# Recalibrated cost model and a second, due-time-driven list-scheduling pass in the kernel's own instruction scheduler

A Trainium2 kernel in Tile, reviewed for correctness before it was run.

## The reference

~~~python
import numpy as np
import jax
import jax.numpy as jnp
def _softmax(x, axis=-1):
    return jax.nn.softmax(x, axis=axis)
def _gelu(x):
    return jax.nn.gelu(x, approximate=True)
def _silu(x):
    return jax.nn.silu(x)
def _sigmoid(x):
    return jax.nn.sigmoid(x)
def _layernorm(x, axis=-1, eps=1e-05):
    m = jnp.mean(x, axis=axis, keepdims=True)
    v = jnp.var(x, axis=axis, keepdims=True)
    return (x - m) / jnp.sqrt(v + eps)
def _scatter_add(tgt, idx, src, axis=0):
    return tgt.at[idx].add(src)
def _segment_sum(src, seg, n):
    return jax.ops.segment_sum(src, seg, n)
kernel_name = 'mk_prb_d2_jaxref_r4_923ec0'
def setup_inputs(seed: int=0):
    np.random.seed(seed)
    _w = jnp.asarray
    def _L0_attn_setup():
        import jax, jax.numpy as jnp
        import numpy as np
        B, T, D, H = (2, 512, 512, 16)
        DH = D // H
        ROPE_BASE = 10000.0
        def _rope(x, cos, sin):
            x0 = x[..., 0::2]
            x1 = x[..., 1::2]
            r0 = cos * x0 - sin * x1
            r1 = sin * x0 + cos * x1
            return jnp.stack((r0, r1), axis=-1).reshape(x.shape)
        key = jax.random.key(seed)
        ks = jax.random.split(key, 5)
        s = D ** (-0.5)
        return {'X': jax.random.normal(ks[0], (B, T, D), dtype=jnp.float32), 'Wq': jax.random.normal(ks[1], (D, D), dtype=jnp.float32) * s, 'Wk': jax.random.normal(ks[2], (D, D), dtype=jnp.float32) * s, 'Wv': jax.random.normal(ks[3], (D, D), dtype=jnp.float32) * s, 'Wo': jax.random.normal(ks[4], (D, D), dtype=jnp.float32) * s}
    _L0_attn_in = _L0_attn_setup()
    def _L0_ffn_setup():
        import jax, jax.numpy as jnp
        import numpy as np
        DIM_IN = 512
        DIM_HIDDEN = 2048
        key = jax.random.key(seed)
        k_x, k_g, k_u, k_d = jax.random.split(key, 4)
        s_in = 1.0 / np.sqrt(DIM_IN)
        s_hid = 1.0 / np.sqrt(DIM_HIDDEN)
        x = jax.random.normal(k_x, (4, 512, DIM_IN), dtype=jnp.float32)
        w_gate = jax.random.uniform(k_g, (DIM_HIDDEN, DIM_IN), jnp.float32, -s_in, s_in)
        w_up = jax.random.uniform(k_u, (DIM_HIDDEN, DIM_IN), jnp.float32, -s_in, s_in)
        w_down = jax.random.uniform(k_d, (DIM_IN, DIM_HIDDEN), jnp.float32, -s_hid, s_hid)
        return {'x': x, 'w_gate': w_gate, 'w_up': w_up, 'w_down': w_down}
    _L0_ffn_in = _L0_ffn_setup()
    def _L1_attn_setup():
        import jax, jax.numpy as jnp
        import numpy as np
        D_MODEL = 512
        N_HEADS = 16
        HEAD_DIM = D_MODEL // N_HEADS
        BATCH = 2
        SEQ = 512
        def apply_rope(x):
            b, h, t, d = x.shape
            half = d // 2
            pos = jnp.arange(t, dtype=x.dtype)[:, None]
            inv_freq = 1.0 / 10000.0 ** (jnp.arange(half, dtype=x.dtype) / half)
            angles = pos * inv_freq[None, :]
            sin = jnp.sin(angles)[None, None]
            cos = jnp.cos(angles)[None, None]
            x1, x2 = (x[..., :half], x[..., half:])
            return jnp.concatenate([x1 * cos - x2 * sin, x1 * sin + x2 * cos], axis=-1)
        key = jax.random.key(seed)
        ks = jax.random.split(key, 5)
        scale = 1.0 / np.sqrt(D_MODEL)
        x = jax.random.normal(ks[0], (BATCH, SEQ, D_MODEL), dtype=jnp.float32)
        Wq = jax.random.normal(ks[1], (D_MODEL, D_MODEL), dtype=jnp.float32) * scale
        Wk = jax.random.normal(ks[2], (D_MODEL, D_MODEL), dtype=jnp.float32) * scale
        Wv = jax.random.normal(ks[3], (D_MODEL, D_MODEL), dtype=jnp.float32) * scale
        Wo = jax.random.normal(ks[4], (D_MODEL, D_MODEL), dtype=jnp.float32) * scale
        return {'x': x, 'Wq': Wq, 'Wk': Wk, 'Wv': Wv, 'Wo': Wo}
    _L1_attn_in = _L1_attn_setup()
    def _L1_ffn_setup():
        import jax, jax.numpy as jnp
        import numpy as np
        HIDDEN = 512
        INTER = 1408
        B, S = (2, 512)
        def _ternary(key, shape):
            return jax.random.randint(key, shape, -1, 2).astype(jnp.float32)
        key = jax.random.key(seed)
        ks = jax.random.split(key, 7)
        x = jax.random.normal(ks[0], (B, S, HIDDEN), dtype=jnp.float32)
        gate_w = _ternary(ks[1], (INTER, HIDDEN))
        up_w = _ternary(ks[2], (INTER, HIDDEN))
        down_w = _ternary(ks[3], (HIDDEN, INTER))
        gate_s = jax.random.uniform(ks[4], (INTER,), minval=0.01, maxval=0.1, dtype=jnp.float32)
        up_s = jax.random.uniform(ks[5], (INTER,), minval=0.01, maxval=0.1, dtype=jnp.float32)
        down_s = jax.random.uniform(ks[6], (HIDDEN,), minval=0.01, maxval=0.1, dtype=jnp.float32)
        return {'x': x, 'gate_w': gate_w, 'up_w': up_w, 'down_w': down_w, 'gate_s': gate_s, 'up_s': up_s, 'down_s': down_s}
    _L1_ffn_in = _L1_ffn_setup()
    _d = {'L0_attn_X': _L0_attn_in['X'], 'L0_attn_Wq': _L0_attn_in['Wq'], 'L0_attn_Wk': _L0_attn_in['Wk'], 'L0_attn_Wv': _L0_attn_in['Wv'], 'L0_attn_Wo': _L0_attn_in['Wo'], 'L0_ffn_w_gate': _L0_ffn_in['w_gate'], 'L0_ffn_w_up': _L0_ffn_in['w_up'], 'L0_ffn_w_down': _L0_ffn_in['w_down'], 'L1_attn_Wq': _L1_attn_in['Wq'], 'L1_attn_Wk': _L1_attn_in['Wk'], 'L1_attn_Wv': _L1_attn_in['Wv'], 'L1_attn_Wo': _L1_attn_in['Wo'], 'L1_ffn_gate_w': _L1_ffn_in['gate_w'], 'L1_ffn_up_w': _L1_ffn_in['up_w'], 'L1_ffn_down_w': _L1_ffn_in['down_w'], 'L1_ffn_gate_s': _L1_ffn_in['gate_s'], 'L1_ffn_up_s': _L1_ffn_in['up_s'], 'L1_ffn_down_s': _L1_ffn_in['down_s']}
    _x0 = _d['L0_attn_X']
    _d['L0_attn_X'] = jax.random.normal(jax.random.fold_in(jax.random.key(seed), 1), (2, 1024, 512), dtype=_x0.dtype)
    del _x0
    return _d
def reference(L0_attn_X, L0_attn_Wq, L0_attn_Wk, L0_attn_Wv, L0_attn_Wo, L0_ffn_w_gate, L0_ffn_w_up, L0_ffn_w_down, L1_attn_Wq, L1_attn_Wk, L1_attn_Wv, L1_attn_Wo, L1_ffn_gate_w, L1_ffn_up_w, L1_ffn_down_w, L1_ffn_gate_s, L1_ffn_up_s, L1_ffn_down_s):
    def _L0_attn_ref(X, Wq, Wk, Wv, Wo):
        import jax, jax.numpy as jnp
        import numpy as np
        B, T, D, H = (2, 512, 512, 16)
        DH = D // H
        ROPE_BASE = 10000.0
        def _rope(x, cos, sin):
            x0 = x[..., 0::2]
            x1 = x[..., 1::2]
            r0 = cos * x0 - sin * x1
            r1 = sin * x0 + cos * x1
            return jnp.stack((r0, r1), axis=-1).reshape(x.shape)
        b, t, d = X.shape
        Q = X @ Wq.T
        K = X @ Wk.T
        V = X @ Wv.T
        Qh = Q.reshape(b, t, H, DH).transpose(0, 2, 1, 3)
        Kh = K.reshape(b, t, H, DH).transpose(0, 2, 1, 3)
        Vh = V.reshape(b, t, H, DH).transpose(0, 2, 1, 3)
        theta = ROPE_BASE ** (-2.0 * jnp.arange(DH // 2, dtype=jnp.float32) / DH)
        angles = jnp.arange(t, dtype=jnp.float32)[:, None] * theta[None, :]
        cos = jnp.cos(angles).astype(X.dtype)
        sin = jnp.sin(angles).astype(X.dtype)
        Qr = _rope(Qh, cos, sin)
        Kr = _rope(Kh, cos, sin)
        scores = jnp.einsum('bhqd,bhkd->bhqk', Qr, Kr) * DH ** (-0.5)
        causal = jnp.triu(jnp.ones((t, t), dtype=bool), 1)
        scores = jnp.where(causal, jnp.finfo(scores.dtype).min, scores)
        pattern = jax.nn.softmax(scores, axis=-1)
        heads = jnp.einsum('bhqk,bhkd->bqhd', pattern, Vh).reshape(b, t, d)
        return heads @ Wo.T
    def _L0_ffn_ref(x, w_gate, w_up, w_down):
        import jax, jax.numpy as jnp
        import numpy as np
        DIM_IN = 512
        DIM_HIDDEN = 2048
        gate = jnp.einsum('bsd,hd->bsh', x, w_gate)
        up = jnp.einsum('bsd,hd->bsh', x, w_up)
        gated = jax.nn.silu(gate) * up
        return jnp.einsum('bsh,dh->bsd', gated, w_down)
    def _L1_attn_ref(x, Wq, Wk, Wv, Wo):
        import jax, jax.numpy as jnp
        import numpy as np
        D_MODEL = 512
        N_HEADS = 16
        HEAD_DIM = D_MODEL // N_HEADS
        BATCH = 2
        SEQ = 512
        def apply_rope(x):
            b, h, t, d = x.shape
            half = d // 2
            pos = jnp.arange(t, dtype=x.dtype)[:, None]
            inv_freq = 1.0 / 10000.0 ** (jnp.arange(half, dtype=x.dtype) / half)
            angles = pos * inv_freq[None, :]
            sin = jnp.sin(angles)[None, None]
            cos = jnp.cos(angles)[None, None]
            x1, x2 = (x[..., :half], x[..., half:])
            return jnp.concatenate([x1 * cos - x2 * sin, x1 * sin + x2 * cos], axis=-1)
        b, t, _ = x.shape
        def proj(W):
            y = jnp.einsum('btd,ed->bte', x, W)
            return y.reshape(b, t, N_HEADS, HEAD_DIM).transpose(0, 2, 1, 3)
        q = apply_rope(proj(Wq))
        k = apply_rope(proj(Wk))
        v = proj(Wv)
        scores = jnp.einsum('bhqd,bhkd->bhqk', q, k) / np.sqrt(HEAD_DIM)
        causal = jnp.tril(jnp.ones((t, t), dtype=bool))
        scores = jnp.where(causal[None, None], scores, -jnp.inf)
        attn = jax.nn.softmax(scores, axis=-1)
        out = jnp.einsum('bhqk,bhkd->bhqd', attn, v)
        out = out.transpose(0, 2, 1, 3).reshape(b, t, D_MODEL)
        return jnp.einsum('btd,ed->bte', out, Wo)
    def _L1_ffn_ref(x, gate_w, up_w, down_w, gate_s, up_s, down_s):
        import jax, jax.numpy as jnp
        import numpy as np
        HIDDEN = 512
        INTER = 1408
        B, S = (2, 512)
        def _ternary(key, shape):
            return jax.random.randint(key, shape, -1, 2).astype(jnp.float32)
        b, s, h = x.shape
        xf = x.reshape(b * s, h)
        g = jnp.einsum('th,ih->ti', xf, gate_w) * gate_s
        u = jnp.einsum('th,ih->ti', xf, up_w) * up_s
        hdn = jax.nn.silu(g) * u
        out = jnp.einsum('ti,hi->th', hdn, down_w) * down_s
        return out.reshape(b, s, -1)
    x = L0_attn_X
    xn = _layernorm(x, axis=-1)
    x = x + _L0_attn_ref(xn, L0_attn_Wq, L0_attn_Wk, L0_attn_Wv, L0_attn_Wo) + _L0_ffn_ref(xn, L0_ffn_w_gate, L0_ffn_w_up, L0_ffn_w_down)
    xn = _layernorm(x, axis=-1)
    x = x + _L1_attn_ref(xn, L1_attn_Wq, L1_attn_Wk, L1_attn_Wv, L1_attn_Wo) + _L1_ffn_ref(xn, L1_ffn_gate_w, L1_ffn_up_w, L1_ffn_down_w, L1_ffn_gate_s, L1_ffn_up_s, L1_ffn_down_s)
    return x
_drawn_inputs = setup_inputs
def setup_inputs(seed=0):
    import zlib
    import numpy as np
    out = dict(_drawn_inputs(seed))
    spreads = {}
    factors = {}
    for name, (base, spread) in spreads.items():
        noise = np.random.default_rng([zlib.crc32(name.encode()), seed]).standard_normal(out[name].shape)
        drawn = base * np.exp(spread * noise) if base else spread * noise
        out[name] = jnp.asarray(drawn.astype(out[name].dtype))
    for name, factor in factors.items():
        out[name] = (out[name] * factor).astype(out[name].dtype)
    return out
~~~

## The kernel before

This version passed the check below.

Parts that the change does not touch are left out, as marked.

~~~python
import re
from contextlib import ExitStack
import numpy as np
import concourse.bass as bass
import concourse.tile as tile
from concourse import mybir
from concourse.masks import make_identity
from concourse._compat import with_exitstack
F32 = mybir.dt.float32
AF = mybir.ActivationFunctionType
ALU = mybir.AluOpType
AX = mybir.AxisListType
PSUM = bass.MemoryType.PSUM
DRAM = bass.MemoryType.DRAM
P = 128
B, T, D, H = 2, 1024, 512, 16
DH = D // H
NT = B * T
TB = 512
QC = T // P
DC = D // P
HG = P // DH
NG = H // HG
QB = 256
NQB = T // QB
SQ = 32
NSQ = QB // SQ
EPS = 1e-5
SCALE = DH ** -0.5
MASKED = -(2.0 ** 100)
HIDDEN = (2048 // P, 1408 // P)
SLICE = 2
LAG = 5
def ts(n, size):
    return slice(n * size, (n + 1) * size)
SWAP = ([d ^ 1 for d in range(DH)], [(d + DH // 2) % DH for d in range(DH)])
class View:
    def __init__(self, tile_, chain, shape, region):
        self.tile, self.chain, self.shape, self.region = tile_, chain, shape, region
    def __getitem__(self, idx):
        idx = idx if isinstance(idx, tuple) else (idx,)
        idx = idx + (slice(None),) * (len(self.shape) - len(idx))
        shape, region = [], []
        for n, i in zip(self.shape, idx):
            if isinstance(i, slice):
                a, b, _ = i.indices(n)
                shape.append(b - a)
                region.append((a, b))
            else:
                region.append((i, i + 1))
        return View(self.tile, self.chain + [("__getitem__", (idx,), {})], shape, self.region if self.chain else region)
    def rearrange(self, pattern, **sizes):
        left, right = (
            [part.strip("()").split() for part in re.findall(r"\([^)]*\)|\S+", side)] for side in pattern.split("->")
        )
        sizes_ = dict(sizes)
        for names, n in zip(left, self.shape):
            known = np.prod([sizes_[x] for x in names if x in sizes_], dtype=int)
            for x in names:
                if x not in sizes_:
                    sizes_[x] = n // int(known)
        shape = [int(np.prod([sizes_[x] for x in names], dtype=int)) for names in right]
        return View(self.tile, self.chain + [("rearrange", (pattern,), sizes)], shape, self.region)
    def unsqueeze(self, dim):
        shape = list(self.shape)
        shape.insert(dim, 1)
        return View(self.tile, self.chain + [("unsqueeze", (dim,), {})], shape, self.region)
    def to_broadcast(self, shape):
        return View(self.tile, self.chain + [("to_broadcast", (shape,), {})], list(shape), self.region)
    def partition_broadcast(self, n):
        return View(self.tile, self.chain + [("partition_broadcast", (n,), {})], [n] + list(self.shape), self.region)
    def real(self):
        t = self.tile.get()
        for name, args, kwargs in self.chain:
            t = getattr(t, name)(*args, **kwargs)
        return t
class Later(View):
    def __init__(self, pool_, tag, shape, make):
        super().__init__(self, [], list(shape), None)
        self.pool, self.tag, self.make, self.got = pool_, tag, make, None
        self.reads, self.writes = [], []
        before = pool_.taken.setdefault(tag, [])
        self.before = before[-1] if before else None
        self.slot = before[-pool_.bufs(tag)] if len(before) >= pool_.bufs(tag) else None
        before.append(self)
        self.first = None
    def get(self):
        if self.got is None:
            self.got = self.make()
        return self.got
class Pool:
    def __init__(self, real, bufs, psum):
        self.real, self.n, self.psum = real, bufs, psum
        self.taken, self.own = {}, {}
    def bufs(self, tag):
        return self.own.get(tag, self.n)
    def tile(self, shape, dtype, tag, name, **kw):
        if "bufs" in kw:
            self.own[tag] = kw["bufs"]
        return Later(self, tag, shape, lambda: self.real.tile(list(shape), dtype, tag=tag, name=name, **kw))
SOON = 100.0
class Op:
    __slots__ = ("eng", "call", "deps", "after", "dur", "lat", "seq", "start", "end", "urgent", "table", "ready")
class Engine:
    def __init__(self, sched, name):
        self.sched, self.name, self.free, self.waiting, self.table = sched, name, 0.0, [], None
    def __getattr__(self, method):
        return lambda *args, **kwargs: self.sched.record(self, method, args, kwargs)
def apart(a, b):
    return a is not None and b is not None and any(x[1] <= y[0] or y[1] <= x[0] for x, y in zip(a, b))
class Schedule:
    SIGNAL = 150.0
    WINDOW = 28
    TABLES = {AF.Exp: "exp", AF.Silu: "silu", AF.Sqrt: "sqrt"}
    def __init__(self, nc):
        self.nc, self.ops, self.mode = nc, [], "full"
        self.tensor, self.vector, self.scalar, self.gpsimd, self.sync = self.engines = [
            Engine(self, name) for name in ("tensor", "vector", "scalar", "gpsimd", "sync")
        ]
    @staticmethod
    def columns(x):
        return int(np.prod(x.shape[1:], dtype=int))
    def cost(self, eng, method, args, kwargs, outs, ins):
        n = self.columns(outs[0]) if outs else 0
        if eng is self.sync:
            size = 4 * int(np.prod((outs or ins)[0].shape, dtype=int))
            return 70.0, 2000.0 + min(2000.0, size * 7.5e-3)
        if eng is self.tensor:
            if method == "transpose":
                mode, t = "full", 130.0
            else:
                lhs, rhs = args[1], args[2]
                small_k, small_m = lhs.shape[0] < P, lhs.shape[1] < P
                mode = "rows" if small_k else "columns" if small_m else "full"
                t = self.columns(rhs) * 1.676 / (1 if mode == "full" else 4)
            if mode != self.mode:
                t += 200.0 if mode == "full" else 100.0
                self.mode = mode
            return t, t
        if eng is self.vector:
            m = max([n] + [self.columns(i) for i in ins])
            two = sum(not i.tile.pool.psum for i in ins) == 2
            t = 60.0 + m * (1.3 if two else 1.15)
            if method == "stream_shuffle":
                t = 730.0
            elif method == "transpose":
                t = 446.0
            return t, t
        if eng is self.scalar:
            t = 160.0 + 0.85 * n
            return t, t
        if method == "affine_select":
            t = 80.0 + 1.7 * n
        elif method in ("memset", "tensor_copy"):
            t = 100.0 + 1.3 * n
        else:
            t = 180.0 + 2.3 * n
        return t, t
    def record(self, eng, method, args, kwargs):
        outs = [a for k, a in kwargs.items() if k == "out" and isinstance(a, View)]
        if "out" not in kwargs and isinstance(args[0], View):
            outs = [args[0]]
        ins = [a for a in args[0 if "out" in kwargs else 1 :] if isinstance(a, View)]
        ins += [a for k, a in kwargs.items() if k != "out" and isinstance(a, View)]
        op = Op()
        op.eng, op.seq, op.start, op.ready = eng, len(self.ops), None, None
        op.dur, op.lat = self.cost(eng, method, args, kwargs, outs, ins)
        op.table = self.TABLES.get(args[2]) if method == "activation" else None
        op.urgent = eng is not self.tensor and any(i.tile.pool.psum == "m" for i in ins)
        op.deps, op.after = [], []
        for view, write in [(i, False) for i in ins] + [(o, True) for o in outs]:
            t = view.tile
            if t.first is None:
                t.first = op
                if t.before and t.before.first is not op:
                    op.after.append(t.before.first)
                if t.slot:
                    op.deps += [o for o, _ in t.slot.writes + t.slot.reads]
                    t.slot.reads = t.slot.writes = ()
            op.deps += [o for o, r in t.writes if not apart(r, view.region)]
            if write:
                op.deps += [o for o, r in t.reads if not apart(r, view.region)]
            assert isinstance(t.writes, list), (t.tag, method)
            (t.writes if write else t.reads).append((op, view.region))
        op.deps = [o for o in set(op.deps) if o is not op]
        target = getattr(getattr(self.nc, eng.name), method)
        def call():
            get = lambda a: a.real() if isinstance(a, View) else a
            target(*[get(a) for a in args], **{k: get(a) for k, a in kwargs.items()})
        op.call = call
        self.ops.append(op)
        if eng is not self.tensor:
            eng.waiting.append(op)
            return
        while any(o.start is None for o in op.deps) or any(o.start is None for o in op.after):
            self.give(None)
        self.begin(op, self.can_start(op))
        self.advance(eng.free)
    def can_start(self, op):
        if op.ready is None:
            if any(o.start is None for o in op.deps) or any(o.start is None for o in op.after):
                return None
            at = max([o.end + (0.0 if o.eng is op.eng and o.eng is not self.sync else self.SIGNAL) for o in op.deps], default=0.0)
            op.ready = max([at] + [o.start + 1.0 for o in op.after])
        return max(op.ready, op.eng.free)
    def begin(self, op, at):
        eng = op.eng
        if op.table and op.table != eng.table:
            eng.table = op.table
            at += 1283.0
        op.start, op.end = at, at + op.lat
        eng.free = at + op.dur
    def give(self, until):
        best = None
        for eng in self.engines[1:]:
            can = [(self.can_start(op), op) for op in eng.waiting[: self.WINDOW]]
            can = [(t, op) for t, op in can if t is not None]
            if not can:
                continue
            t = min(t for t, _ in can)
            if best is None or t < best[0]:
                other = lambda op: op.table is not None and op.table != eng.table
                best = t, min((not op.urgent, other(op), op.seq, op) for u, op in can if u <= t + 1.0)[3]
        if best is None or (until is not None and best[0] >= until):
            assert until is not None or best is not None, "nothing can start"
            return False
        op = best[1]
        op.eng.waiting.remove(op)
        self.begin(op, best[0])
        return True
    def advance(self, until):
        while self.give(until):
            pass
    def settled(self, t):
        ops = [o for o, _ in t.tile.writes] + [o for o, _ in t.tile.reads]
        return float("inf") if any(o.start is None for o in ops) else max((o.end for o in ops), default=0.0)
    def emit(self):
        while any(eng.waiting for eng in self.engines):
            self.give(None)
        for op in sorted(self.ops, key=lambda op: (op.start, op.seq)):
            op.call()
@with_exitstack
def two_layers(ctx: ExitStack, tc: tile.TileContext, x_in, attn_w, ffn_w, ffn_s, rope, out):
    ctx.enter_context(tc.manual_schedule())
    nc = Schedule(tc.nc)
    def pool(name, bufs, space=None):
        real = ctx.enter_context(tc.tile_pool(name=name, bufs=bufs, **({"space": space} if space else {})))
        return Pool(real, bufs, {"p_m": "m"}.get(name, "other") if space is PSUM else None)
    const = pool("const", 1)
    fixed = const.real
    xp = pool("xp", 1)
    wqk_p = pool("wqk", 1)
    wv_p = pool("wv", 1)
    wo_p = pool("wo", 2)
    tab_p = pool("tab", 1)
    wgu_p = pool("wgu", 2)
    ws_p = pool("ws", 1)
    wd_p = pool("wd", 2 * SLICE)
    hp = pool("hp", 4 * SLICE)
    q_p = pool("q", 3)
    k_p = pool("k", 2)
    op = pool("op", 5)
    tp = pool("tp", 2 * (LAG + 1))
    acc_p = pool("acc", 1)
    mb_p = pool("mb", 2)
    t5_p = pool("t5", 4)
    tmp = pool("tmp", 2)
    small = pool("small", 2)
    dram = pool("dram", 4, DRAM)
    xd = pool("xd", 1, DRAM)
    p_st = pool("p_st", 2, PSUM)
    p_av = pool("p_av", 1, PSUM)
    p_m = pool("p_m", 1, PSUM)
    bank_last, bank_held, bank_of = [None] * 3, [False] * 3, {}
    def bank_free(n):
        return nc.settled(bank_last[n]) if bank_last[n] else 0.0
    def bank(name, shape=(P, TB), hold=False):
        nc.advance(nc.tensor.free)
        n = min((n for n in range(3) if not bank_held[n]), key=lambda n: (bank_free(n), bank_last[n].first.seq if bank_last[n] else 0))
        bank_held[n] = hold
        t = bank_last[n] = p_m.tile(list(shape), F32, tag=f"m{n}", name=name)
        if hold:
            bank_of[name] = n
        return t
    def let_go(name):
        bank_held[bank_of.pop(name)] = False
    ident = fixed.tile([P, P], F32, tag="ident", name="ident")
    make_identity(tc.nc, ident)
    eps = fixed.tile([P, 1], F32, tag="eps", name="eps")
    tc.nc.gpsimd.memset(eps, EPS)
    ones = fixed.tile([P, DH], F32, tag="ones", name="ones")
    tc.nc.gpsimd.memset(ones, 1.0)
    gate_s, up_s, down_s = ffn_s
    gs = const.tile([P, gate_s.shape[1]], F32, tag="gs", name="gs")
    us = const.tile([P, up_s.shape[1]], F32, tag="us", name="us")
    ds_ = const.tile([P, D], F32, tag="ds", name="ds")
    phases = [(layer, b) for layer in range(2) for b in range(B)]
    x_mid = [xd.tile([P, D], F32, tag=f"xm{t}", name=f"xm{t}") for t in range(NT // P)]
# ... lines 299 to 303 left out
    def load_raw(ph, t):
# ... lines 305 to 307 left out
        raw_x[ph, t] = tmp.tile([P, D], F32, tag="xs", name=f"xr{ph}_{t}")
        nc.sync.dma_start(out=raw_x[ph, t], in_=source(ph, t))
    def ln_stats(ph, t):
        tb, q = divmod(t, 4)
        if q == 0:
            stats[ph, tb] = small.tile([P, 4, 2], F32, tag=f"mv{tb}", name=f"mv{ph}_{tb}")
        st = small.tile([P, 6], F32, tag="st", name=f"st{ph}_{t}")
        nc.vector.bn_stats(st, raw_x.pop((ph, t)))
        nc.vector.bn_aggr(stats[ph, tb][:, q, :], st)
        if q == 3 and (ph == 0 or tb == 1):
            ln_root(ph, range(tb + 1) if ph else [tb])
    def ln_root(ph, tbs):
        for tb in tbs:
            mv = stats[ph, tb]
            rstd = small.tile([P, 4], F32, tag=f"rstd{tb}", name=f"rstd{ph}_{tb}")
            nc.scalar.activation(rstd, mv[:, :, 1], AF.Sqrt, bias=eps)
            stats[ph, tb] = (mv, rstd)
    def ln_factors(ph, tbs):
        for tb in tbs:
            mv, rstd = stats[ph, tb]
            nc.vector.reciprocal(rstd, rstd)
            off = small.tile([P, 4], F32, tag=f"off{tb}", name=f"off{ph}_{tb}")
            nc.vector.scalar_tensor_tensor(off, mv[:, :, 0], -1.0, rstd, ALU.mult, ALU.mult)
            stats[ph, tb] = (rstd, off)
    normed = {}
    def ln_scale(ph, t):
# ... lines 334 to 336 left out
        n = tmp.tile([P, D], F32, tag="xs", name=f"xn{t}") if ph == 0 else s
        nc.scalar.activation(n, s, AF.Identity, bias=off[:, q : q + 1], scale=rstd[:, q : q + 1])
        normed[ph, t] = n
    def ln_transpose(ph, t):
        tb, q = divmod(t, 4)
        if q == 0:
            xnT[ph, tb] = xp.tile([P, DC, TB], F32, tag=f"xnT{tb}", name=f"xnT{ph}_{tb}")
        s = normed.pop((ph, t))
        tr = bank(f"tr{ph}_{t}", (P, DC, P))
        for c in range(DC):
            nc.tensor.transpose(tr[:, c, :], s[:, ts(c, P)], ident)
        nc.scalar.copy(xnT[ph, tb][:, :, ts(q, P)], tr)
        if tb == 1:
            ln_sums(ph, q)
    def ln_sums(ph, q):
        if q == 0:
            xs[ph] = [xp.tile([P, 2, TB], F32, tag=f"xs{n}", name=f"xs{n}_{ph}") for n in (1, 2, 4)]
        t1, t2, t4 = (t[:, :, ts(q, P)] for t in xs[ph])
        b11, b21 = (xnT[ph, 0][:, 2 * c : 2 * c + 2, ts(q, P)] for c in range(2))
        b12, b22 = (xnT[ph, 1][:, 2 * c : 2 * c + 2, ts(q, P)] for c in range(2))
        nc.gpsimd.tensor_tensor(t1, b12, b11, ALU.subtract)
        nc.gpsimd.tensor_tensor(t2, b22, t1, ALU.subtract)
        nc.gpsimd.tensor_tensor(t4, b21, t2, ALU.subtract)
    def ln_last_sum(ph):
        for c in range(2):
            b12, b22 = xnT[ph, 1][:, c, :], xnT[ph, 1][:, 2 + c, :]
            nc.gpsimd.tensor_tensor(b12, b22, b12, ALU.subtract)
    class Unit:
        def sums(self):
            a, b = self.weights()
            self.s12 = ws_p.tile([P, 2, 2, P], F32, tag="ws12", name=f"ws12{self.name}")
            nc.gpsimd.tensor_tensor(self.s12[:, 0], b[:, 0:2, :], b[:, 2:4, :], ALU.add)
            nc.gpsimd.tensor_tensor(self.s12[:, 1], self.s12[:, 0], a[:, 0:2, :], ALU.subtract)
        def more_sums(self):
            a, b = self.weights()
            self.s4 = ws_p.tile([P, 2, P], F32, tag="ws4", name=f"ws4{self.name}")
            nc.gpsimd.tensor_tensor(self.s4, a[:, 2:4, :], self.s12[:, 1], ALU.subtract)
            nc.gpsimd.tensor_tensor(b[:, 0:2, :], a[:, 0:2, :], b[:, 0:2, :], ALU.subtract)
        def product(self, bank, a, b, start=False):
            for c in range(2):
                nc.tensor.matmul(
                    bank,
                    a[:, c, :],
# ... lines 380 to 383 left out
                )
        def needs(self, kind):
            if kind == "second":
                return [self.one, self.s12]
# ... lines 388 to 392 left out
        def first(self):
            self.begin()
            a, _ = self.weights()
            x0 = xnT[self.ph, 0]
# ... lines 397 to 409 left out
        def third(self, nxt):
# ... lines 411 to 413 left out
            if nxt:
                nxt.sums()
            nc.vector.tensor_tensor(self.p5, self.x, self.p5, ALU.add)
            self.c22(self.p5)
            self.product(self.y, self.s4, x1[:, 2:4])
# ... lines 419 to 427 left out
    def keep(bank, name):
        t = t5_p.tile([P, TB], F32, tag="t5", name=name)
# ... lines 430 to 432 left out
    def load_wqk(ph, g, which):
        layer, _ = phases[ph]
        w = wqk_p.tile([P, DC, P], F32, tag=f"w{which}", name=f"w{which}{ph}_{g}")
        src = attn_w[layer]["qk".index(which)]
        nc.sync.dma_start(out=w, in_=src[:, ts(g, P)].rearrange("(c p) e -> p c e", p=P))
        wqk[ph, g, which] = w
    def load_next_wqk(ph, g, which):
        if (ph, g) != (len(phases) - 1, NG - 1):
            load_wqk(*((ph, g + 1) if g + 1 < NG else (ph + 1, 0)), which)
    turned = {}
    def rotated(ph, g, which, half, raw):
        layer, _ = phases[ph]
        turned[ph, g] = turned.get((ph, g), 0) + 1
        name = f"{which}{ph}_{g}_{half}"
        if which == "q":
            dst = qT[ph, g, half] = q_p.tile([P, TB], F32, tag="q", name=f"{name}T")
        else:
            if (ph, g) not in kT:
                kT[ph, g] = k_p.tile([P, T], F32, tag="k", name=f"k{ph}_{g}T")
# ... lines 452 to 454 left out
        swapped = tmp.tile([P, TB], F32, tag="swapped", name=f"sw_{name}")
        nc.vector.stream_shuffle(swapped, raw, SWAP[layer])
        nc.gpsimd.tensor_tensor(raw, raw, cos[:, cols], ALU.mult)
        nc.vector.tensor_tensor(swapped, swapped, sin[:, cols], ALU.mult)
        nc.gpsimd.tensor_tensor(dst, raw, swapped, ALU.add)
    def project_qk(ph, which, half):
        ps = bank(f"ps_{which}{ph}_{half}")
        for c in range(DC):
            nc.tensor.matmul(
                ps, wqk[ph, 0, which][:, c, :], xnT[ph, half][:, c, :], start=(c == 0), stop=(c == DC - 1)
            )
# ... lines 466 to 468 left out
    class QueriesKeys(Unit):
        def __init__(self, ph, g, opens):
            self.ph, self.g, self.name, self.opens = ph, g, f"_qk{ph}_{g}", opens
        def weights(self):
            return wqk[self.ph, self.g, "q"], wqk[self.ph, self.g, "k"]
        def begin(self):
            pass
        def c11(self, bank, one):
            nc.vector.tensor_tensor(one, bank, one, ALU.add)
            rotated(self.ph, self.g, "q", 0, one)
        def c22(self, k1):
            rotated(self.ph, self.g, "k", 1, k1)
        def c12(self, bank, u):
            nc.vector.tensor_tensor(u, bank, u, ALU.add)
            rotated(self.ph, self.g, "q", 1, u)
        def c21(self, bank):
            rotated(self.ph, self.g, "k", 0, keep(bank, f"raw{self.name}"))
            for which in "qk":
                load_next_wqk(self.ph, self.g, which)
            if self.g == NG - 1 and self.ph + 1 < len(phases):
                load_tables(self.ph + 1)
    def load_tables(ph):
# ... lines 491 to 495 left out
        for n, name in enumerate(("cos", "sin")):
            t = tab_p.tile([P, T], F32, tag=name, name=f"{name}{layer}")
            nc.sync.dma_start(out=t, in_=rope[layer, n])
            ts_.append(t)
        tables[ph] = ts_
    wv = {}
    def load_wv(ph):
        layer, _ = phases[ph]
        wv[ph] = wv_p.tile([P, DC, D], F32, tag="wv", name=f"wv{ph}")
        nc.sync.dma_start(out=wv[ph], in_=attn_w[layer][2].rearrange("(c p) e -> p c e", p=P))
    def project_v(ph, t):
        x0, x1, t1 = xnT[ph, 0], xnT[ph, 1], xs[ph][0]
        cols = ts(t, P)
        def product(bank, a, c0, start):
            for c in range(2):
                nc.tensor.matmul(
                    bank,
                    a[:, c, cols],
# ... lines 514 to 524 left out
        for n in (0, 4):
            v[ph, t + n] = xp.tile([P, D], F32, tag=f"v{t + n}", name=f"v{ph}_{t + n}")
        nc.vector.tensor_tensor(v[ph, t + 4], ps1, both, ALU.add)
        product(ps0, x0[:, 2:4], 2, False)
        let_go(f"ps_v{ph}_{t}")
        nc.scalar.copy(v[ph, t], ps0)
        if t == QC // 2 - 1 and ph + 1 < len(phases):
            load_wv(ph + 1)
    parts = {}
    def load_x(ph, t):
        layer, b = phases[ph]
        x[ph, t] = xp.tile([P, D], F32, tag=f"x{t}", name=f"x{ph}_{t}")
        nc.sync.dma_start(out=x[ph, t], in_=source(ph, t))
        parts[ph, t] = HIDDEN[layer] + NG
    def onto_x(ph, t, ps, n):
        layer, b = phases[ph]
        xt = x[ph, t]
        nc.vector.tensor_tensor(xt, ps, xt, ALU.add)
        parts[ph, t] -= n
        if parts[ph, t] == 0:
            row = b * QC + t
            nc.sync.dma_start(out=x_mid[row] if layer == 0 else out[ts(row, P), :], in_=xt)
            if ph + 1 < len(phases):
                fill.at(now[0] + 1, lambda: load_x(ph + 1, t))
    wo = {}
    def load_wo(ph, g):
        layer, _ = phases[ph]
        wo[ph, g] = wo_p.tile([P, D], F32, tag="wo", name=f"wo{ph}_{g}")
        nc.sync.dma_start(out=wo[ph, g], in_=attn_w[layer][3][ts(g, P), :])
    projected = {}
    def output(ph, g, t, ps, stop):
        nc.tensor.matmul(ps, oT[ph, g, t // 2][:, ts(t % 2, P)], wo[ph, g], start=True, stop=stop)
        projected[ph, g] = projected.get((ph, g), 0) + 1
        if projected[ph, g] == QC and ph * NG + g + 2 < len(phases) * NG:
            load_wo(*divmod(ph * NG + g + 2, NG))
    def output_alone(ph, g, t):
# ... lines 561 to 565 left out
    def load_gu(ph, k):
        layer, _ = phases[ph]
        for name, src in zip("gu", ffn_w[layer]):
            w = wgu_p.tile([P, DC, P], F32, tag=f"w{name}", name=f"w{name}{ph}_{k}")
            nc.sync.dma_start(out=w, in_=src[:, ts(k, P)].rearrange("(c p) h -> p c h", p=P))
            wgu[ph, k, name] = w
    def load_down(ph, k):
        layer, _ = phases[ph]
        n = hidden_order.index((ph, k)) + 1
        if 1 < n < len(hidden_order):
            load_gu(*hidden_order[n])
        wd[ph, k] = wd_p.tile([P, D], F32, tag="wd", name=f"wd{ph}_{k}")
        nc.sync.dma_start(out=wd[ph, k], in_=ffn_w[layer][2][ts(k, P), :])
    def hidden(ph, k, tb):
        ps = {}
        def product(name):
            ps[name] = bank(f"{name}{ph}_{k}_{tb}")
            for c in range(DC):
                nc.tensor.matmul(
                    ps[name], wgu[ph, k, name][:, c, :], xnT[ph, tb][:, c, :], start=(c == 0), stop=(c == DC - 1)
                )
        def gate():
# ... lines 588 to 590 left out
            hT[ph, k, tb] = hp.tile([P, TB], F32, tag="hT", name=f"hT{ph}_{k}_{tb}")
            nc.scalar.activation(hT[ph, k, tb], ps["g"], AF.Silu)
        def up():
            product("u")
            h = hT[ph, k, tb]
            nc.vector.tensor_tensor(h, ps["u"], h, ALU.mult)
        return gate, up
    class Hidden(Unit):
# ... lines 599 to 602 left out
        def begin(self):
            load_down(self.ph, self.k)
            self.h = [hp.tile([P, TB], F32, tag="hT", name=f"hT{self.name}_{tb}") for tb in range(2)]
            for tb in range(2):
                hT[self.ph, self.k, tb] = self.h[tb]
        def c11(self, bank, one):
            nc.vector.tensor_tensor(self.h[0], bank, one, ALU.add)
        def c22(self, up):
            self.up = up
            layer, _ = phases[self.ph]
            if layer == 1:
                w = wd[self.ph, self.k]
                nc.scalar.mul(w, w, us[:, self.k : self.k + 1])
                nc.gpsimd.tensor_tensor(w, w, ds_, ALU.mult)
        def c12(self, bank, u):
            nc.vector.tensor_tensor(self.h[1], bank, u, ALU.add)
        def c21(self, bank):
            layer, _ = phases[self.ph]
            k = self.k
            for h in self.h:
                nc.scalar.activation(h, h, AF.Silu, scale=1.0 if layer == 0 else gs[:, k : k + 1])
            nc.vector.tensor_tensor(self.h[0], bank, self.h[0], ALU.mult)
            nc.gpsimd.tensor_tensor(self.h[1], self.up, self.h[1], ALU.mult)
    def down(ph, ks, t, g):
        ps = bank(f"d{ph}_{ks[0]}_{t}")
        if g is not None:
            output(ph, g, t, ps, False)
        for k in ks:
            nc.tensor.matmul(
                ps,
                hT[ph, k, t // 4][:, ts(t % 4, P)],
                wd[ph, k],
                start=(g is None and k == ks[0]),
                stop=(k == ks[-1]),
            )
        onto_x(ph, t, ps, len(ks) + (g is not None))
    waiting, rows = [], [0]
    found = []
    def transpose_maxima(now=False):
        while found and (now or nc.settled(found[0].m1) <= nc.tensor.free):
            found.pop(0).maxima()
            spread_maxima()
    def spread_maxima():
        while waiting and rows[0] < 2:
            rows[0] += 1
            waiting.pop(0).spread()
    class Run:
# ... lines 650 to 654 left out
        def scores(self, n):
# ... lines 656 to 658 left out
            st = [p_st.tile([P, 2, 4, P], F32, tag="st", name=f"sc{self.name}_{n}_{h2}") for h2 in range(2)]
            for k in (1, 0):
                off = 1 if last and k == 0 else 0
                for j in range(HG):
                    rows = slice(j * DH, (j + 1) * DH)
                    nc.tensor.matmul(
                        st[j // 2][:, j % 2, 2 * k + off : 2 * k + 2, :],
                        k_[rows, ts(2 * n + 1 - k, P)],
                        q[rows, q0 + off * P : q0 + QB],
                        start=True,
                        stop=True,
                    )
            if n == 0:
                self.rmax = small.tile([P, 2, NQB, 4, NSQ], F32, tag="rmax", name=f"rmax{self.name}")
            for h2 in range(2):
                s = self.s[n, h2] = tp.tile([P, 4, 2, P], F32, tag="s", name=f"s{self.name}_{n}_{h2}")
                a = 1 if last else 0
                nc.scalar.activation(
                    s[:, a:], st[h2].rearrange("p j b q -> p b j q")[:, a:], AF.Copy, scale=SCALE
                )
        def mask(self, n):
            for h2 in range(2):
                d = self.s[n, h2][:, 1:3].rearrange("p b j q -> p (b j) q")
                nc.gpsimd.affine_select(
                    out=d,
                    in_=d,
# ... lines 685 to 689 left out
                )
            nc.gpsimd.memset(self.rmax[:, :, n, 0, :], MASKED)
        def blocks(self, n, h2):
            a = 1 if n == self.steps - 1 else 0
            nc.vector.tensor_reduce(
                self.rmax[:, h2, n, a:].rearrange("p k b -> p (k b)"),
                self.s[n, h2][:, a:].rearrange("p k j q -> p (k j q)").rearrange("p (b s) -> p b s", s=SQ),
                AX.X,
                ALU.max,
                apply_transpose=True,
            )
            if (n, h2) == (self.steps - 1, 1):
                self.m1 = small.tile([P, 2, 2 * NSQ], F32, tag="m1", name=f"m1_{self.name}")
                nc.vector.tensor_reduce(
                    self.m1,
                    self.rmax[:, :, : self.steps].rearrange("p h n (k q) b -> p h (q b) (n k)", k=2),
                    AX.X,
                    ALU.max,
                )
        def maxima(self):
            tr = bank(f"mtr{self.name}", (HG * NSQ, P))
            nc.tensor.transpose(tr, self.m1.rearrange("p h b -> p (h b)"), ident)
            m2 = small.tile([HG * NSQ, SQ], F32, tag="m2", name=f"m2_{self.name}")
            nc.vector.tensor_reduce(m2, tr.rearrange("c (a p) -> c p a", p=SQ), AX.X, ALU.max)
            self.md = dram.tile([HG * NSQ, SQ], F32, tag="md", name=f"md{self.name}")
            nc.sync.dma_start(out=self.md, in_=m2)
            waiting.append(self)
        def spread(self):
            self.mb = mb_p.tile([P, 2, 2, 2 * P], F32, tag="mb", name=f"mb{self.name}")
            nc.sync.dma_start(
                out=self.mb.rearrange("p h b q -> p (h b q)"),
                in_=self.md.rearrange("c s -> (c s)").partition_broadcast(P),
            )
        def subtract(self, n, h2):
            s = self.s[n, h2].rearrange("p (k b) j q -> p k b (j q)", k=2)
            m = self.mb[:, h2]
            if n == self.steps - 1:
                nc.vector.tensor_tensor(s[:, 0, 1], s[:, 0, 1], m[:, 1], ALU.subtract)
                nc.vector.tensor_tensor(s[:, 1], s[:, 1], m, ALU.subtract)
                if h2 == 1:
# ... lines 730 to 737 left out
        def summed(self, n, h2):
            e = self.s[n, h2].rearrange("p (k b) j q -> p k b (j q)", k=2)
            last = n == self.steps - 1
            if n == 0:
                self.acc[h2] = acc_p.tile([P, 2, 2 * P], F32, tag=f"acc{h2}", name=f"acc{self.name}_{h2}")
# ... lines 743 to 755 left out
        def weighted(self, n):
            if n == 0:
                self.av = p_av.tile([P, 2, QB], F32, tag="av", name=f"av{self.name}")
# ... lines 759 to 780 left out
        def normalise(self):
            o = oT[self.ph, self.g, self.qb] = op.tile([P, QB], F32, tag="oT", name=f"oT{self.name}")
            sT = tmp.tile([P, NSQ, SQ], F32, tag="sT", name=f"sT{self.name}", bufs=1)
            nc.vector.transpose(sT.rearrange("p b s -> p (b s)"), self.av[:, 1, :])
            rec = small.tile([P, NSQ], F32, tag="rec", name=f"rec{self.name}")
            nc.vector.reciprocal(rec, sT[:, :, 0])
            rT = tmp.tile([P, NSQ, SQ], F32, tag="rT", name=f"rT{self.name}", bufs=1)
# ... lines 788 to 802 left out
    class Fill:
        def __init__(self):
# ... lines 805 to 807 left out
            self.unit = None
        def at(self, step, fn):
            self.timed.append((step, fn))
        def add(self, cost, fn, kind="other", unit=None, slice_=0):
            self.main.append((cost, fn, kind, unit, slice_))
        def add_unit(self, unit, slice_=0, at=None):
            items = [
                (4.0, unit.first, "first", unit, slice_),
# ... lines 816 to 820 left out
            self.main[at:at] = items
        def left(self, end):
            n = 8.0 * len(self.values) + sum(item[0] for item in self.main) + self.later
            n += sum(len(d[2]) for d in self.downs) + 14.0 * len(self.qk)
# ... lines 825 to 874 left out
        def choose(self, step):
# ... lines 876 to 887 left out
            if main and not full:
                needs = main[3].needs(main[2]) if isinstance(main[3], Unit) else main[3]() if main[3] else []
                main_wait = self.wait(needs, 0 if main[2] in ("third", "fourth") else 1)
                if main_wait <= SOON or not main[0]:
                    return one
            else:
                main_wait = float("inf")
            if self.ready_down():
                _, p, ks, t = self.downs[0]
                if self.wait([hT[p, k, t // 4] for k in ks]) < main_wait or full or not main:
                    return (lambda: self.do_down(step)), 2.0
            if v:
# ... lines 900 to 921 left out
    PROJ = 4.0
    slices = [0]
    def queue_phase(ph):
# ... lines 925 to 943 left out
        for k0 in range(0, n, SLICE):
# ... lines 945 to 947 left out
            for k in ks:
                if k > 0:
                    fill.add_unit(units[ph, k], slices[0])
                if waits:
                    fill.main.insert(len(fill.main) - 3, (0.0, waits, "other", None, 0))
                    waits = None
            def queue_downs(ks=ks, s=slices[0]):
# ... lines 955 to 960 left out
        def raw(t):
            if t < QC:
                load_raw(nxt, t)
        def scale(t):
            if t < QC:
                ln_scale(nxt, t)
# ... lines 967 to 1101 left out
def kernel(**inputs):
# ... lines 1103 to 1117 left out
    given = {
        k[3:]: nc.dram_tensor(k, v.shape, mybir.dt.from_np(v.dtype), kind="ExternalInput").ap()
        for k, v in arrays.items()
    }
    out = nc.dram_tensor("out", (NT, D), F32, kind="ExternalOutput").ap()
# ... lines 1123 to 1135 left out
~~~

## The change

The change gives the host-side scheduler a finer timing model: per-engine-pair signal delays, an overlap allowance between instructions on one engine, refitted costs, and a model of the port that the vector engine and GpSimd share. After all operations are recorded and placed once, `again()` walks the dependence graph backwards to give each operation a latest due time. It then schedules the whole kernel a second time, choosing by due time and no longer limited to a window of 28. The tensor engine's order is kept, and the instructions are emitted by the new start times, so that other engines do critical work sooner and fill idle time.

~~~diff
--- before.py
+++ after.py
@@ -99,22 +99,25 @@
             self.own[tag] = kw["bufs"]
         return Later(self, tag, shape, lambda: self.real.tile(list(shape), dtype, tag=tag, name=name, **kw))
 SOON = 100.0
 class Op:
-    __slots__ = ("eng", "call", "deps", "after", "dur", "lat", "seq", "start", "end", "urgent", "table", "ready")
+    __slots__ = ("eng", "call", "deps", "after", "dur", "lat", "seq", "start", "end", "urgent", "table", "ready", "locks")
 class Engine:
     def __init__(self, sched, name):
         self.sched, self.name, self.free, self.waiting, self.table = sched, name, 0.0, [], None
     def __getattr__(self, method):
         return lambda *args, **kwargs: self.sched.record(self, method, args, kwargs)
 def apart(a, b):
     return a is not None and b is not None and any(x[1] <= y[0] or y[1] <= x[0] for x, y in zip(a, b))
 class Schedule:
-    SIGNAL = 150.0
+    SIGNAL = {"tensor": {"gpsimd": 360.0}, "vector": {"tensor": 57.0}, "scalar": {"tensor": 54.0, "gpsimd": 78.0}}
+    SIGNAL_ELSE = {"tensor": 100.0, "vector": 34.0, "scalar": 32.0, "gpsimd": 33.0, "sync": 100.0}
+    BESIDE = {"vector": 78.0, "scalar": 105.0, "gpsimd": 40.0}
+    PORT = 135.0
     WINDOW = 28
     TABLES = {AF.Exp: "exp", AF.Silu: "silu", AF.Sqrt: "sqrt"}
     def __init__(self, nc):
-        self.nc, self.ops, self.mode = nc, [], "full"
+        self.nc, self.ops, self.mode, self.port = nc, [], "full", 0.0
         self.tensor, self.vector, self.scalar, self.gpsimd, self.sync = self.engines = [
             Engine(self, name) for name in ("tensor", "vector", "scalar", "gpsimd", "sync")
         ]
     @staticmethod
@@ -126,37 +129,46 @@
             size = 4 * int(np.prod((outs or ins)[0].shape, dtype=int))
             return 70.0, 2000.0 + min(2000.0, size * 7.5e-3)
         if eng is self.tensor:
             if method == "transpose":
-                mode, t = "full", 130.0
+                mode, t = "full", 131.0
             else:
                 lhs, rhs = args[1], args[2]
                 small_k, small_m = lhs.shape[0] < P, lhs.shape[1] < P
                 mode = "rows" if small_k else "columns" if small_m else "full"
                 t = self.columns(rhs) * 1.676 / (1 if mode == "full" else 4)
             if mode != self.mode:
-                t += 200.0 if mode == "full" else 100.0
+                t += {"full": 218.0, "columns": 100.0, "rows": 200.0}[mode]
                 self.mode = mode
-            return t, t
+            return t, t + 163.0
+        m = max([n] + [self.columns(i) for i in ins])
         if eng is self.vector:
-            m = max([n] + [self.columns(i) for i in ins])
-            two = sum(not i.tile.pool.psum for i in ins) == 2
-            t = 60.0 + m * (1.3 if two else 1.15)
             if method == "stream_shuffle":
-                t = 730.0
-            elif method == "transpose":
-                t = 446.0
-            return t, t
-        if eng is self.scalar:
-            t = 160.0 + 0.85 * n
-            return t, t
-        if method == "affine_select":
-            t = 80.0 + 1.7 * n
+                t = 735.0
+            elif method == "reciprocal":
+                t = 204.0
+            elif method == "tensor_reduce" and not kwargs.get("apply_transpose"):
+                t = (150.0 if ins[0].tile.pool.psum else 110.0) + m * (0.93 if ins[0].tile.pool.psum else 1.85)
+            elif method == "bn_aggr":
+                t = 182.0
+            else:
+                t = 160.0 + m * 1.04
+        elif eng is self.scalar:
+            t = (190.0 if method == "activation" and args[2] in self.TABLES else 150.0) + 0.85 * n
+            for k in ("bias", "scale"):
+                t += 105.0 if isinstance(kwargs.get(k), View) else 0.0
+            t += 140.0 if method == "mul" else 0.0
+        elif method == "affine_select":
+            t = 150.0 + 0.95 * n
         elif method in ("memset", "tensor_copy"):
-            t = 100.0 + 1.3 * n
+            t = 100.0 + 1.16 * n
         else:
-            t = 180.0 + 2.3 * n
-        return t, t
+            t = 184.0 + 2.12 * n
+        return t - self.BESIDE[eng.name], t
+    def locks(self, eng, method, ins):
+        if eng is self.gpsimd:
+            return method != "memset"
+        return eng is self.vector and method == "tensor_tensor" and not any(i.tile.pool.psum for i in ins)
     def record(self, eng, method, args, kwargs):
         outs = [a for k, a in kwargs.items() if k == "out" and isinstance(a, View)]
         if "out" not in kwargs and isinstance(args[0], View):
             outs = [args[0]]
@@ -165,9 +177,10 @@
         op = Op()
         op.eng, op.seq, op.start, op.ready = eng, len(self.ops), None, None
         op.dur, op.lat = self.cost(eng, method, args, kwargs, outs, ins)
         op.table = self.TABLES.get(args[2]) if method == "activation" else None
-        op.urgent = eng is not self.tensor and any(i.tile.pool.psum == "m" for i in ins)
+        op.urgent = eng is not self.tensor and any(i.tile.pool.psum in ("m", "av") for i in ins)
+        op.locks = self.locks(eng, method, ins)
         op.deps, op.after = [], []
         for view, write in [(i, False) for i in ins] + [(o, True) for o in outs]:
             t = view.tile
             if t.first is None:
@@ -199,18 +212,24 @@
     def can_start(self, op):
         if op.ready is None:
             if any(o.start is None for o in op.deps) or any(o.start is None for o in op.after):
                 return None
-            at = max([o.end + (0.0 if o.eng is op.eng and o.eng is not self.sync else self.SIGNAL) for o in op.deps], default=0.0)
+            at = max([self.seen(o, op.eng) for o in op.deps], default=0.0)
             op.ready = max([at] + [o.start + 1.0 for o in op.after])
-        return max(op.ready, op.eng.free)
+        return max(op.ready, op.eng.free, self.port - self.PORT if op.locks else 0.0)
+    def seen(self, o, eng):
+        if o.eng is eng and eng is not self.sync:
+            return o.end - self.BESIDE.get(eng.name, o.end - o.start)
+        return o.end + self.SIGNAL.get(o.eng.name, {}).get(eng.name, self.SIGNAL_ELSE[o.eng.name])
     def begin(self, op, at):
         eng = op.eng
         if op.table and op.table != eng.table:
             eng.table = op.table
             at += 1283.0
         op.start, op.end = at, at + op.lat
         eng.free = at + op.dur
+        if op.locks:
+            self.port = op.end
     def give(self, until):
         best = None
         for eng in self.engines[1:]:
             can = [(self.can_start(op), op) for op in eng.waiting[: self.WINDOW]]
@@ -236,17 +255,65 @@
         return float("inf") if any(o.start is None for o in ops) else max((o.end for o in ops), default=0.0)
     def emit(self):
         while any(eng.waiting for eng in self.engines):
             self.give(None)
+        self.again()
         for op in sorted(self.ops, key=lambda op: (op.start, op.seq)):
             op.call()
+    def again(self):
+        ops = sorted(self.ops, key=lambda op: (op.start, op.seq))
+        tensor = [op for op in ops if op.eng is self.tensor]
+        before = {b: a for a, b in zip(tensor, tensor[1:])}
+        end = max(op.end for op in ops)
+        due = dict.fromkeys(ops, end)
+        for op in reversed(ops):
+            start = due[op] - op.lat
+            for o in op.deps:
+                due[o] = min(due[o], start - (self.seen(o, op.eng) - o.end))
+            for o in op.after:
+                due[o] = min(due[o], start + o.lat)
+            if op in before:
+                o = before[op]
+                due[o] = min(due[o], start + o.lat - o.dur)
+        left, then = {}, {op: [] for op in ops}
+        for op in ops:
+            needs = set(op.deps) | set(op.after) | ({before[op]} if op in before else set())
+            left[op] = len(needs)
+            for o in needs:
+                then[o].append(op)
+        for op in ops:
+            op.start, op.ready = None, None
+        self.port = 0.0
+        known = {eng: [] for eng in self.engines}
+        for eng in self.engines:
+            eng.free, eng.table = 0.0, None
+        for op in ops:
+            if not left[op]:
+                known[op.eng].append(op)
+        for _ in ops:
+            best = None
+            for eng in self.engines:
+                if known[eng]:
+                    can = [(self.can_start(op), op) for op in known[eng]]
+                    t = min(t for t, _ in can)
+                    if best is None or t < best[0]:
+                        best = t, eng, can
+            t, eng, can = best
+            other = lambda op: 2000.0 if op.table is not None and op.table != eng.table else 0.0
+            at, op = min(((u, op) for u, op in can if u <= t + 1.0), key=lambda x: (due[x[1]] - x[1].lat + other(x[1]), x[1].seq))
+            known[eng].remove(op)
+            self.begin(op, at)
+            for o in then[op]:
+                left[o] -= 1
+                if not left[o]:
+                    known[o.eng].append(o)
 @with_exitstack
 def two_layers(ctx: ExitStack, tc: tile.TileContext, x_in, attn_w, ffn_w, ffn_s, rope, out):
     ctx.enter_context(tc.manual_schedule())
     nc = Schedule(tc.nc)
     def pool(name, bufs, space=None):
         real = ctx.enter_context(tc.tile_pool(name=name, bufs=bufs, **({"space": space} if space else {})))
-        return Pool(real, bufs, {"p_m": "m"}.get(name, "other") if space is PSUM else None)
+        return Pool(real, bufs, {"p_m": "m", "p_av": "av"}.get(name, "other") if space is PSUM else None)
     const = pool("const", 1)
     fixed = const.real
     xp = pool("xp", 1)
     wqk_p = pool("wqk", 1)
~~~

## The check

The check is the build for the chip, then a run in the instruction-level simulator with its race detector on. The run must end, and the outputs must be finite and agree with the reference within bounds. The ways it can end:

A. it passes
B. a data race: two accesses to the same memory (SBUF, PSUM or DRAM) that nothing orders, a PSUM bank conflict among them
C. a semaphore race: a wait that different increments can meet, or an increment or clear that is not ordered with a wait and can change what the wait sees
D. deadlock or hang: instructions wait on each other for ever, whether the build finds the cycle, the simulator stops, or the run times out
E. NaN or inf turns up in an output or on the way
F. wrong values: finite, but they differ from the reference by more than the check allows
G. a read of memory that was never written or still holds another tile's data, or an access out of bounds
H. the build refuses the kernel: no space, an operand or instruction that the hardware rules do not allow, or a check of the builder such as low-precision accumulation
I. the chip stops the program with an error

## The review, before the run

The arithmetic, shapes, pools and masks are untouched. What changes is emission order, so the question is whether the recorded edges alone force a legal order.

**Checked and found safe**
- Graph walk: recorded order is topological and `needs` joins `deps`, `after` and the tensor chain `before`. `known` therefore never runs empty.
- Start times: on the vector engine, the scalar engine and GpSimd a same-engine dependent starts at `o.end - BESIDE`, which equals `o.start + dur`, and `dur` is positive for every cost; on the tensor engine `before` and `eng.free` keep the order. Cross-engine and DMA edges add a positive delay, and `after` adds 1.0. Sorting by `(start, seq)` respects every recorded edge.
- `due` reads the first pass's `start` and `end` before they are reset. `ready`, `free`, `table` and `port` are all reset.
- PSUM: 4 + 1 + 3 banks. Matmul order is kept by `before`, so accumulation flags still fall in the same order.
- PSUM, `xnT`, `xs` and `kT`: later partial writes come after tensor work that already follows the old tile's readers, so slot order holds transitively.
- DRAM `x_mid` and `md` are `Later` tiles with ordinary read-after-write edges.

**Least trusted: edges that `record` never makes**

Slot reuse and tag order are attached only to the first recorded access, under `if t.first is None`. A later access gets edges only from overlapping regions, through `not apart(r, view.region)`. Nothing makes it follow `t.first`. The old pass hid this, because an operation entered the queue only when recorded and only 28 were considered. `again()` removes both limits.

The operation to test this on is in `mask`: `nc.gpsimd.memset(self.rmax[:, :, n, 0, :], MASKED)`.
- It has no inputs.
- In a run with more than one step, `blocks(0, 0)` should already have touched `rmax`, so the memset is not `t.first`. It gets no slot edge and no `after`. (The step loop is not shown, but with up to four steps per run this order is hard to avoid.)
- `blocks` writes `rmax[:, h2, n, a:]`. Earlier steps differ in dimension 2. The last step has `a = 1` against the memset's index 0. All are `apart`, and the only reader (`m1`) is recorded later.

So `deps` and `after` are both empty, `left[op]` is 0, and the memset is in `known` at time 0.

Numbers:
- 4 phases × 4 groups × 4 query blocks give 64 runs. All but the one-step query block qualify, so 48 memsets are free at time 0.
- Each covers 2·8 = 16 columns, so its `dur` is 100 + 18.6 − 40 ≈ 79 ns. All 48 take about 3.8 µs.
- A weight or activation load of 256 KiB ends near 2000 + 1966 ns in the model, plus 100 for the signal. GpSimd has nothing else to choose before that, and the pass never idles an engine that has ready work.

Emission therefore begins with memsets into dozens of different `rmax` tiles. The pool is `small = pool("small", 2)`, so the tag has two slots. The first two memsets take them. The third tile needs a slot whose holder is released only after its `blocks` writes and its `m1` reduction. Those depend on scores that come much later in emission and on GpSimd work (`sums`, `affine_select`) queued behind the blocked memset.

Letting other ready work pass does not help. The one-step run between them does carry its `after` edge, so it first writes `rmax` behind all the early tiles. Those tiles cannot finish before that run does, because tensor order is fixed. The wait is circular, and the build should report a slot deadlock.

In the old pass the same memset started no earlier than GpSimd's own current time, near its step, so two slots sufficed.

A secondary doubt is `acc_p` with one slot, if `summed` first fills it in two disjoint pieces.

**Chances:** A 8%, B 2%, C 1%, D 76%, E 1%, F 1%, G 7%, H 4%, I 0%.

Forecast: D

## The result

The version deadlocked.

~~~text
DeadlockException: Deadlock detected!
Tile rmax0_0_2_146 (needed by I-147, InstMemset from kernel.py::202) is waiting for a slot of tag 'rmax' of pool 'small' (bufs=2); all of that tag's slots are held by rmax0_0_0_138, rmax0_0_1_142.
Tile sw_k0_0_1_472 (needed by I-473, InstStreamShuffle from kernel.py::202) is waiting for a slot of tag 'swapped' of pool 'tmp' (bufs=2); all of that tag's slots are held by sw_k0_0_0_375, sw_q0_0_0_388.
Tile xr1_4_492 (needed by I-493, InstDMACopy from kernel.py::202) is waiting for a slot of tag 'xs' of pool 'tmp' (bufs=2); all of that tag's slots are held by xr1_2_455, xr1_3_469.
If the tiles on a line above must be live at the same time, raise bufs= for their tag or give some of them another tag.
  line 1190, in kernel: with tile.TileContext(nc) as tc:
~~~

## The repair

A later version passed the same check. Against the failing version:

~~~diff
--- before.py
+++ after.py
@@ -184,18 +184,20 @@
         for view, write in [(i, False) for i in ins] + [(o, True) for o in outs]:
             t = view.tile
             if t.first is None:
                 t.first = op
                 if t.before and t.before.first is not op:
                     op.after.append(t.before.first)
                 if t.slot:
                     op.deps += [o for o, _ in t.slot.writes + t.slot.reads]
                     t.slot.reads = t.slot.writes = ()
+            elif t.first is not op:
+                op.after.append(t.first)
             op.deps += [o for o, r in t.writes if not apart(r, view.region)]
             if write:
                 op.deps += [o for o, r in t.reads if not apart(r, view.region)]
             assert isinstance(t.writes, list), (t.tag, method)
             (t.writes if write else t.reads).append((op, view.region))
         op.deps = [o for o in set(op.deps) if o is not op]
         target = getattr(getattr(self.nc, eng.name), method)
         def call():
             get = lambda a: a.real() if isinstance(a, View) else a
~~~

## Why

**The fault.** `record` attaches the slot edge and the tag-order edge of a tile only under `if t.first is None`, that is, to its first recorded access. A later access gets edges only from overlapping regions, through `if not apart(r, view.region)`. Nothing else makes it follow `t.first`.

The memset `nc.gpsimd.memset(self.rmax[:, :, n, 0, :], MASKED)` has no inputs. `blocks` writes `rmax` at an earlier `n`, or at the same `n` from index `a = 1`, so every region is apart from the memset's. Where an earlier step's `blocks` was recorded first, the memset has no incoming edges at all.

The old pass hid the gap. An operation joined `eng.waiting` only when recorded, could not start before `op.eng.free`, and was considered only within `WINDOW`. `again()` starts from the whole graph: `if not left[op]:` puts the memset in `known` at time 0. Operations are then emitted by the new start times.

**How the message comes about.** The three `rmax` tiles were opened in the order rmax0_0_0_138, rmax0_0_1_142, rmax0_0_2_146. The first two hold both slots. The third, wanted by I-147, an `InstMemset`, waits for them.

A holder is released after its `blocks` writes and its `m1` reduction. Those need scores, which read `kT`. The first half of that key tile is finished by `nc.gpsimd.tensor_tensor(dst, raw, swapped, ALU.add)`. Its `swapped` tile, sw_k0_0_0_375, was opened well after I-147. If `tc.manual_schedule()` keeps each engine's emission order, as the held `swapped` slots suggest, this GpSimd work stands behind the blocked memset. That closes the circle.

The other two lines of the message follow from it:
- sw_k0_0_0_375 and sw_q0_0_0_388 come before sw_k0_0_1_472. They still hold both `swapped` slots, since their GpSimd adds cannot run, so the shuffle I-473 waits on them.
- xr1_2_455 and xr1_3_469 come before xr1_4_492. Their `bn_stats` is on the vector engine, presumably behind I-473, so the load I-493 waits on them.

**The repair.** The two lines `elif t.first is not op:` and `op.after.append(t.first)` do it. Every later access now starts after the tile's first one, which carries the slot dependencies and the tag order. The memset no longer has zero predecessors, unless it is itself the first access to the first tile of the tag.

The guard keeps an operation that touches one tile twice from waiting on itself. The waits that `after` imposes are honoured in `can_start`, in `due` and in `left`.

This is a cure, not silence. The missing order is recorded, no slot count is raised, and the two secondary waits go away with no line of their own.

The new costs, `SIGNAL`, `BESIDE`, `PORT`, `locks` and the wider `urgent` are unchanged in the version that passes, so they are not the fault.

**Not settled.**
- The step counts and the order of `mask` and `blocks` are in lines left out, so which operation first touches each `rmax` tile is inferred.
- No run shows whether another tag, one in `acc_p` for example, had the same gap, though the repair covers every tile.
- Whether raising `bufs` for `rmax`, as the tool suggests, would suffice is not run.

## On a chip

The build refuses the kernel, so nothing reaches a chip. By the Trainium skill's PSUM page the GpSimd queue is strict FIFO, and its page on debugging hangs names unsatisfiable waits as a cause, so the same instruction order with real waits would be expected to hang; this is inferred and not run.

## The review in hindsight

The review was right in letter, place and cause. The deciding step was: "So `deps` and `after` are both empty, `left[op]` is 0, and the memset is in `known` at time 0." It reached this by asking which recorded access carries the slot edge, then finding one access whose region overlaps no access recorded before it.

One detail is loose. The review says "All but the one-step query block qualify, so 48 memsets are free at time 0". The first tile of a tag has neither `before` nor `slot`, so its first access carries no tag or slot edge whatever its step count. The tool shows rmax0_0_0 holding a slot beside rmax0_0_1, with rmax0_0_2 waiting. If rmax0_0_0 belongs to a one-step run and the memset is its first access, the count is 49 and the third tile is reached one run sooner. `Later.__init__` shows this with `before[-1] if before else None`.

The paragraph beginning "Letting other ready work pass does not help" was not needed for the stop that occurred. The swapped-slot line points to GpSimd work standing still behind the memset.

## What to carry to other kernels

When a scheduler gains freedom to reorder, list every order that the old one kept only through recording time or a window, and check that each is now an explicit edge. Look for operations with no inputs that write a separate region of a shared tile: if slot and tag edges hang only on the tile's first access, such an operation can open the tile too early. Count how many of them are ready at time 0 against the slots of the tag.
